# A change to a kernel

A Trainium2 kernel in raw Bass. Each change is traced through the code before it is run; then its result is given, and at the end why.

## The inputs

The reference program's inputs, by name, type and shape:

~~~text
x: float32 [16, 256, 128]
ctx_1024: float32 [16, 64, 128]
L0_xattn_Wq: float32 [128, 128]
L0_xattn_bq: float32 [128]
L0_xattn_Wk: float32 [128, 128]
L0_xattn_bk: float32 [128]
L0_xattn_Wv: float32 [128, 128]
L0_xattn_bv: float32 [128]
L0_xattn_Wo: float32 [128, 128]
L0_xattn_bo: float32 [128]
L0_ffn_Wr: float32 [128, 8]
L0_ffn_br: float32 [8]
L0_ffn_W1: float32 [8, 128, 512]
L0_ffn_b1: float32 [8, 512]
L0_ffn_W2: float32 [8, 512, 128]
L0_ffn_b2: float32 [8, 128]
~~~

## The kernel

This version passes the check below. Parts that the changes do not touch are left out, as marked.

~~~python
import numpy as np
import concourse.bass as bass
from concourse import mybir
from contextlib import ExitStack
F32 = mybir.dt.float32
F32R = mybir.dt.float32r
U32 = mybir.dt.uint32
ALU = mybir.AluOpType
ACT = mybir.ActivationFunctionType
AX_X = mybir.AxisListType.X
P = 128
HEADS = 16
SLOTS = 4
EPS = 1e-5
_WIDTHS = [("ident", P), ("wq_t", P), ("wk_t", P), ("wr", 8), ("bq_col", 1), ("bk_col", 1), ("head_mask", SLOTS),
           ("half_mask", 2), ("max_rows", 2), ("v_fill", 32), ("wv_t", P), ("wo_t", P),
           ("bv_rep", P), ("bo_row", P), ("br_row", 8)]
COL = {}
_at = 0
for _name, _w in _WIDTHS:
    COL[_name] = (_at, _at + _w)
    _at += _w
CONST_W = _at
FIRST_W = COL["wv_t"][0]
def xattn_moe_kernel(nc, x, ctx_t, consts, experts, out):
    B, TOK, D = x.shape
    KEYS = ctx_t.shape[2]
    QT = TOK // P
    HD = D // HEADS
    FC = 4
    F = FC * P
    NE = experts.shape[0]
    HALF = P // 2
    GROUPS = 4
    PAIRS = HEADS // 2
    SCALE = 1.0 / float(np.sqrt(np.float32(HD)))
    assert D == P and QT == 2 and 2 * KEYS == P and HD == 8 and SLOTS == 4 and B == 16
    with ExitStack() as ctx:
        def sb(name, shape, dt=F32):
            return ctx.enter_context(nc.sbuf_tensor(name, shape, dt))
        def psum(name):
            return ctx.enter_context(nc.psum_tensor(name, [P, 2, TOK], F32))
        def sem(name):
            return ctx.enter_context(nc.semaphore(name))
        QB = 3
# ... lines 46 to 48 left out
        minus_half = sb("minus_half", [P, QT])
        minus_one = sb("minus_one", [P, QT])
        eps_sb = sb("eps_sb", [P, QT])
        zeros = sb("zeros", [P, TOK])
        table_in = sb("table_in", [P, QT])
        stats1 = sb("stats1", [P, 2, QT, 6])
        mv1 = sb("mv1", [P, B, QT, 2])
        rstd1 = sb("rstd1", [P, B, QT, 1])
        ve1 = sb("ve1", [P, B, QT, 1])
        nm1 = sb("nm1", [P, B, QT, 1])
        shift1 = sb("shift1", [P, B, QT, 1])
        stats2 = sb("stats2", [P, 2, QT, 6])
        mv2 = sb("mv2", [P, 2, QT, 2])
        rstd2 = sb("rstd2", [P, 2, QT, 1])
        ve2 = sb("ve2", [P, 2, QT, 1])
        xn1 = sb("xn1", [P, B, QT, D])
        xn1_t = sb("xn1_t", [P, TOK])
        q_parts = sb("q_parts", [P, 2, 2, TOK], F32R)
        q_stack = sb("q_stack", [P, QB, SLOTS, TOK], F32R)
        k_parts = sb("k_parts", [P, 2, B * KEYS], F32R)
        k_stack = sb("k_stack", [P, SLOTS, B * KEYS])
        k_all = sb("k_all", [P, SLOTS, B * KEYS], F32R)
        k_diag = sb("k_diag", [P, SLOTS, B, 2, KEYS], F32R)
        v_all = sb("v_all", [P, B, PAIRS, 2 * HD, 2])
        negmax = sb("negmax", [P, 2, QT, HEADS])
        negmax_t = sb("negmax_t", [HEADS, 2, TOK], F32R)
        probs_t = sb("probs_t", [P, PAIRS, TOK])
        heads_sb = sb("heads_sb", [P, 2, TOK])
        numer = sb("numer", [P, 2, TOK])
        denom = sb("denom", [P, 2, TOK])
        inv_sum = sb("inv_sum", [P, TOK])
        attn_t = sb("attn_t", [P, TOK])
        bo_all = sb("bo_all", [P, D])
        x_bo = sb("x_bo", [P, 2, QT, D])
        x1 = sb("x1", [P, 4, QT, D])
        x1_b2 = sb("x1_b2", [P, 2, QT, D])
        xn2 = sb("xn2", [P, 2, QT, D])
        xn2_t = sb("xn2_t", [P, 3, TOK])
        tok_sum = sb("tok_sum", [P, 2])
        route = sb("route", [1, NE])
        route_top = sb("route_top", [1, 8])
        expert_id = sb("expert_id", [1, 2, 8], U32)
        EW = F + FC + F + D
        ew = sb("ew", [P, 3, EW])
        hid_t = sb("hid_t", [P, 2, FC, TOK])
        y_sb = sb("y_sb", [P, 2, QT, D])
        bank_a, bank_b, bank_c, bank_d, bank_e, bank_f, bank_g, bank_q = [psum(f"bank_{k}") for k in "abcdefgq"]
        MAX_BANK = [bank_a, bank_b, bank_c, bank_d]
        SCORE_BANK = [bank_e, bank_f, bank_a, bank_b]
        UP_BANK = [bank_c, bank_d]
        def const(name):
            a, b = COL[name]
            return cst[:, a:b]
        def const_col(name, k):
            a = COL[name][0] + k
            return cst[:, a:a + 1]
        def b1_of(par, c):
            return ew[:, par, F + c:F + c + 1]
        def w2_of(par, c):
            return ew[:, par, F + FC + c * D:F + FC + (c + 1) * D]
        def b2_of(par):
            return ew[:, par, F + FC + F:EW]
        def flat(bank):
            return bank.rearrange("p a t -> p (a t)")
        XLOADS = [0, 1, 2, 4, 10, B]
        PIECE = 4
        CLOADS = [0, 4, 8, B]
        STATS_AT = {-3: (0,), -2: (1,), 0: (2, 3), 1: (4, 5), 2: (6, 7), **{t: (t + 5,) for t in range(3, B - 5)}}
        SCALE_AT = {-3: ((0, 1),), -2: ((1, 2),), 0: ((2, 3),), 1: ((3, 4),), 2: ((4, 6),), 3: ((6, 8),),
                    **{t: ((t + 4, t + 5),) for t in range(4, B - 4)}}
        XN_AT = {1: (3,), 2: (4,), 3: (5,), 4: (6, 7), **{t: (t + 3,) for t in range(5, B - 3)}}
        LATE = 1
        ENDING = 2
        VLATE = 4
        FILLERS = {3: 2}
        RAMP = 5
        def late(n):
            return n < LATE
        def ending(n):
            return n >= ENDING
        ON_DVE = 2
        x_in = [sem(f"x_in{k}") for k in range(len(XLOADS) - 1)]
        cst_in = [sem(f"cst_in{k}") for k in range(2)]
        ctx_in = [sem(f"ctx_in{k}") for k in range(len(CLOADS) - 1)]
        kstack_in = [sem(f"kstack_in{k}") for k in range(3)]
        qstack_in = [sem(f"qstack_in{k}") for k in range(QB)]
        max_in = [sem(f"max_in{k}") for k in range(QB)]
        up_in = [sem(f"up_in{k}") for k in range(3)]
        down_in = [sem(f"down_in{k}") for k in range(3)]
        y_out = [sem(f"y_out{k}") for k in range(2)]
        numer_in = sem("numer_in")
        denom_in = sem("denom_in")
        qzero_done = sem("qzero_done")
        qzero_pool = sem("qzero_pool")
        klo_done = sem("klo_done")
        kall_dve = sem("kall_dve")
        kzero_dve = sem("kzero_dve")
        xn1_dve = sem("xn1_dve")
        bo_done = sem("bo_done")
        st1_raw = sem("st1_raw")
        st1_done = sem("st1_done")
        max_done = sem("max_done")
        qlo_done = sem("qlo_done")
        inv_done = sem("inv_done")
        x1_done = sem("x1_done")
        st2_raw = sem("st2_raw")
        st2_done = sem("st2_done")
        route_done = sem("route_done")
        top_done = sem("top_done")
        id_done = sem("id_done")
        y_done = sem("y_done")
        khi_done = sem("khi_done")
        kall_act = sem("kall_act")
        v_act = sem("v_act")
        xn1_act = sem("xn1_act")
        xn1t_done = sem("xn1t_done")
        qhi_done = sem("qhi_done")
        maxt_done = sem("maxt_done")
        hid_done = sem("hid_done")
        exp_done = sem("exp_done")
        heads_out = sem("heads_out")
        xn2t_done = sem("xn2t_done")
        k_proj = sem("k_proj")
        v_proj = sem("v_proj")
        bv_proj = sem("bv_proj")
        tr1_done = sem("tr1_done")
        q_proj = sem("q_proj")
        smax_done = sem("smax_done")
        tmax_done = sem("tmax_done")
        s_done = sem("s_done")
        pv_done = sem("pv_done")
        o_proj = sem("o_proj")
        tr2_done = sem("tr2_done")
        logit_done = sem("logit_done")
        up_done = sem("up_done")
        down_done = sem("down_done")
        zeros_set = sem("zeros_set")
        half_set = sem("half_set")
        kzero_pool = sem("kzero_pool")
        nm1_done = sem("nm1_done")
        shift1_done = sem("shift1_done")
        kdiag_done = sem("kdiag_done")
        vfill_done = sem("vfill_done")
        ve1_done = sem("ve1_done")
        rstd1_done = sem("rstd1_done")
        ve2_done = sem("ve2_done")
        rstd2_done = sem("rstd2_done")
        xn2_done = sem("xn2_done")
        xn2_dve = sem("xn2_dve")
        attn_done = sem("attn_done")
        xbo_done = sem("xbo_done")
        x1b2_done = sem("x1b2_done")
        STEPS = range(-3, B + 6)
        def maxt_bank(n):
            return bank_d if n < RAMP else bank_f
        LAST = B - 1
        def due(t, k):
            return [n for n in range(B) if n + k - (n == LAST and k >= 2) == t]
        def split2(n):
            return max(n + 1 - (B - 2), 0)
        def up_bank(n, half):
            return (bank_a, bank_b)[half] if n == LAST else UP_BANK[half]
        def down_bank(n):
            return bank_e if n == LAST else bank_g
        def live(n):
            return 0 <= n < B
        KGROUPS = [(0, PIECE), (PIECE, 2 * PIECE), (2 * PIECE, B)]
        def k_bank(g):
            return flat(bank_f) if g == 2 else bank_g[:, 1, :]
        def k_cols(g):
            return slice(KGROUPS[g][0] * KEYS, KGROUPS[g][1] * KEYS)
        def v_bank(c):
            return bank_g[:, c // 3, :]
        def cols_of(c):
            return slice(c * PIECE * KEYS, (c + 1) * PIECE * KEYS)
        block = ctx.enter_context(nc.Block())
        @block.sync
        def _(sp):
            def load_x(k):
                a, b = XLOADS[k], XLOADS[k + 1]
                sp.dma_start(x_sb[:, a:b], x[a:b].rearrange("b (p q) d -> p b q d", q=QT)).then_inc(x_in[k], 16)
# ... lines 230 to 233 left out
            def stack_k(g):
                cols = k_cols(g)
                if g == 0:
                    sp.wait_ge(kzero_dve, 1)
                else:
                    sp.wait_ge(kzero_pool, 1)
                sp.wait_ge(khi_done, g + 1)
                for row in range(2):
                    sp.dma_start(k_stack[row::4, :, cols], k_parts[:, 0, cols].bitcast(F32)
                                 ).then_inc(kstack_in[g], 16)
                sp.wait_ge(klo_done, g + 1)
                sp.dma_start(k_stack[2::4, :, cols], k_parts[:, 1, cols].bitcast(F32)).then_inc(kstack_in[g], 16)
            def stack_q_high(n):
                buf = n % QB
                sp.wait_ge(qhi_done, n + 1)
                if n <= 1:
                    sp.wait_ge(qzero_done, n + 1)
                if n == 2:
                    sp.wait_ge(qzero_pool, 1)
                if n >= QB:
                    sp.wait_ge(s_done, GROUPS * (n - QB + 1))
                for row in (0, 2):
                    sp.dma_start(q_stack[row::4, buf].bitcast(F32), q_parts[:, n % 2, 0, :].bitcast(F32)
                                 ).then_inc(qstack_in[buf], 16)
            def stack_q_low(n):
                buf = n % QB
                sp.wait_ge(qlo_done, n + 1)
                sp.dma_start(q_stack[1::4, buf].bitcast(F32), q_parts[:, n % 2, 1, :].bitcast(F32)
                             ).then_inc(qstack_in[buf], 16)
            def stack_max(n):
                buf = n % QB
                sp.wait_ge(maxt_done, n + 1)
                if n >= QB:
                    sp.wait_ge(s_done, GROUPS * (n - QB + 1))
                sp.dma_start(q_stack[3::32, buf].bitcast(F32), negmax_t[:, n % 2, :].bitcast(F32)
                             ).then_inc(max_in[buf], 16)
            def split_heads(n):
                sp.wait_ge(heads_out, n + 1)
                if n >= 2:
                    sp.wait_ge(inv_done, n - 1)
                sp.dma_start(denom[:, n % 2], heads_sb[1::2]).then_inc(denom_in, 16)
                if n >= 2:
                    sp.wait_ge(attn_done, n - 1)
                sp.dma_start(numer[:, n % 2], heads_sb[0::2]).then_inc(numer_in, 16)
            def load_expert(n):
                buf = n % 3
                sp.wait_ge(id_done, n + 1)
                if n >= 3:
                    sp.wait_ge(down_done, n - 2)
                    sp.wait_ge(x1b2_done, n - 2)
                e = sp.value_load(expert_id[0:1, n % 2, 0:1], min_val=0, max_val=NE - 1)
                for a, b, landed in ((0, F + FC, up_in), (F + FC, EW, down_in)):
                    sp.dma_start(ew[:, buf, a:b], experts[bass.ds(e, 1), :, a:b].rearrange("o p c -> p (o c)")
                                 ).then_inc(landed[buf], 16)
            def store_y(n):
                par = n % 2
                sp.wait_ge(y_done, n + 1)
                sp.dma_start(out[n:n + 1].rearrange("b (p q) d -> p (b q d)", q=QT),
                             y_sb[:, par].rearrange("p q d -> p (q d)")).then_inc(y_out[par], 16)
            for t in STEPS:
                for n in due(t, 6):
                    store_y(n)
                if live(t - 2) and t - 2 < LAST:
                    split_heads(t - 2)
                if live(t + 1) and t < RAMP:
                    stack_q_high(t + 1)
                for n in due(t, 4):
# ... lines 301 to 304 left out
                if live(t):
                    stack_max(t)
                if live(t + 1) and t >= RAMP:
                    stack_q_high(t + 1)
                if live(t + 1):
# ... lines 310 to 325 left out
        def _(pool):
# ... lines 327 to 331 left out
            def zero_q():
                nc.gpsimd.memset(q_stack[:, 2].bitcast(F32), 0.0).then_inc(qzero_pool, 1)
            def scale1(a, b):
                group = slice(a, b)
                def like(c):
                    return c[:].unsqueeze(1).unsqueeze(3).to_broadcast([P, b - a, QT, 1])
# ... lines 338 to 350 left out
            def norm2(n):
# ... lines 352 to 359 left out
                if n >= 2:
                    pool.wait_ge(tr2_done, n - 1)
                for q in range(1 if split2(n) else QT):
                    nc.gpsimd.tensor_scalar(xn2[:, par, q, :], x1[:, n % 4, q, :], mv2[:, par, q, 0:1],
                                            rstd2[:, par, q, :], ALU.subtract, ALU.mult).then_inc(xn2_done, 1)
            def diag_k(c, h):
                some = slice(PIECE * c, PIECE * (c + 1))
                pool.wait_ge(kstack_in[min(c, 2)], 16 * 3)
                nc.gpsimd.tensor_scalar(k_diag[:, :, some, h, :],
                                        k_stack[:, :, cols_of(c)].rearrange("p s (b k) -> p s b k", k=KEYS),
                                        const_col("half_mask", h), const_col("max_rows", h), ALU.mult, ALU.add
                                        ).then_inc(kdiag_done, 1)
            def fill_v(c):
                mine = v_all[:, PIECE * c:PIECE * (c + 1)].rearrange("p b c r k -> p (b c) (r k)")
                nc.gpsimd.tensor_copy(mine, const("v_fill").unsqueeze(1).to_broadcast([P, PIECE * PAIRS, 32])
                                      ).then_inc(vfill_done, 1)
            def add_bo(n):
                if n == 0:
                    pool.wait_ge(bo_done, 1)
                if n >= 2:
                    pool.wait_ge(x1_done, n - 1)
                nc.gpsimd.tensor_tensor(x_bo[:, n % 2], x_sb[:, n],
                                        bo_all[:].unsqueeze(1).to_broadcast([P, QT, D]), ALU.add
                                        ).then_inc(xbo_done, 1)
            def normalise_heads(n):
                pool.wait_ge(inv_done, n + 1)
                pool.wait_ge(numer_in, 16 * (n + 1))
                if n >= 1:
                    pool.wait_ge(o_proj, n)
                nc.gpsimd.tensor_tensor(attn_t[:], numer[:, n % 2], inv_sum[:], ALU.mult).then_inc(attn_done, 1)
            def add_b2(n):
                pool.wait_ge(down_in[n % 3], 16 * (n // 3 + 1))
                if n >= 2:
                    pool.wait_ge(y_done, n - 1)
                nc.gpsimd.tensor_tensor(x1_b2[:, n % 2], x1[:, n % 4], b2_of(n % 3).unsqueeze(1).to_broadcast([P, QT, D]),
                                        ALU.add).then_inc(x1b2_done, 1)
            pool.wait_ge(half_set, 3)
            for t in STEPS:
                if t == 0:
                    pool.wait_ge(xn1_dve, 2 * QT)
                    zero_q()
                    fill_v(0)
                    diag_k(0, 0)
                    diag_k(0, 1)
                if t == 1:
                    fill_v(1)
                if t == 2:
                    fill_v(2)
                    fill_v(3)
                if live(t - 3) and t - 3 < LAST:
                    normalise_heads(t - 3)
                for n in due(t, 5):
                    if RAMP < t < LAST + 2:
                        add_b2(n)
                for a, b in SCALE_AT.get(t, ()):
                    scale1(a, b)
                for n in due(t, 2):
                    add_bo(n)
                if live(t - 3) and t - 3 < LAST:
                    norm2(t - 3)
                for n in due(t, 5):
                    if t <= RAMP or t >= LAST + 2:
                        add_b2(n)
                if t == LAST + 2:
                    norm2(LAST)
                if t == 1:
                    diag_k(1, 0)
                    diag_k(1, 1)
                if t in (5, 6, 7, 8):
                    diag_k((t - 1) // 2, (t - 1) % 2)
        @block.scalar
        def _(act):
            act.dma_start(cst[:, 0:FIRST_W], consts[:, 0:FIRST_W]).then_inc(cst_in[0], 16)
            act.dma_start(cst[:, FIRST_W:], consts[:, FIRST_W:]).then_inc(cst_in[1], 16)
            for k in (1, 2):
                some = slice(CLOADS[k], CLOADS[k + 1])
                act.dma_start(ctx_sb[:, some], ctx_t[some].rearrange("b p k -> p b k")).then_inc(ctx_in[k], 16)
            act.wait_ge(half_set, 1)
            nc.scalar.activation(table_in[:], minus_half[:], ACT.Exp)
            def high_k(g):
                act.wait_ge(k_proj, g + 1)
                nc.scalar.activation(k_parts[:, 0, k_cols(g)], k_bank(g), ACT.Identity, bias=const("bk_col")
                                     ).then_inc(khi_done, 1)
            def place_k(c, slots):
                act.wait_ge(khi_done, min(c, 2) + 1)
                for m in slots:
                    nc.scalar.activation(k_all[:, m, cols_of(c)], k_parts[:, 0, cols_of(c)].bitcast(F32), ACT.Copy,
                                         scale=const_col("head_mask", m)).then_inc(kall_act, 1)
            def v_of(c):
                act.wait_ge(v_proj, max(c + 1, 4) if c >= 2 else c + 1)
                act.wait_ge(vfill_done, c + 1)
                for h in range(2):
                    rows = slice(HALF * h, HALF * (h + 1))
                    mine = v_all[rows, PIECE * c:PIECE * (c + 1)].rearrange("p b c r k -> p (b c) r k")
                    nc.scalar.copy(mine[:, :, HD * h:HD * (h + 1), 0],
                                   v_bank(c)[rows].rearrange("p (c d) -> p c d", d=HD)).then_inc(v_act, 1)
            def normalise_x(n):
                act.wait_ge(shift1_done, n + 1 - ON_DVE)
                for q in range(QT):
                    nc.scalar.activation(xn1[:, n, q, :], x_sb[:, n, q, :], ACT.Identity, bias=shift1[:, n, q, :],
                                         scale=rstd1[:, n, q, :]).then_inc(xn1_act, 1)
            def high_q(n):
                par = n % 2
                act.wait_ge(q_proj, n + 1)
                if n >= 2:
                    act.wait_ge(qstack_in[(n - 2) % QB], 48 * ((n - 2) // QB + 1))
                    act.wait_ge(smax_done, n - 1)
                nc.scalar.activation(q_parts[:, par, 0, :], bank_q[:, 1, :], ACT.Identity,
                                     bias=const("bq_col")).then_inc(qhi_done, 1)
            def exp_group(n, g):
                act.wait_ge(s_done, GROUPS * n + g + 1)
                if g == 0 and n >= 1:
                    act.wait_ge(pv_done, n)
                nc.scalar.activation(probs_t[:, 2 * g:2 * g + 2, :], SCORE_BANK[g][:], ACT.Exp,
                                     scale=SCALE).then_inc(exp_done, 1)
            def copy_heads(n):
                act.wait_ge(pv_done, n + 1)
                if n >= 1:
                    act.wait_ge(numer_in, 16 * n)
                    act.wait_ge(denom_in, 16 * n)
                nc.scalar.copy(heads_sb[:], bank_a[:] if n == LAST else bank_g[:]).then_inc(heads_out, 1)
            def xn2_transposed(n):
                par = n % 2
                act.wait_ge(tr2_done, n + 1)
                if n >= 2:
                    act.wait_ge(logit_done, n - 1)
                if n >= 3:
                    act.wait_ge(up_done, 2 * (n - 2))
                nc.scalar.activation(xn2_t[:, n % 3, :], bank_f[:, 0, :], ACT.Identity,
                                     accum_out=tok_sum[:, par:par + 1]).then_inc(xn2t_done, 1)
            def max_transposed(n):
                par = n % 2
                act.wait_ge(tmax_done, n + 1)
                if n >= 2:
                    act.wait_ge(max_in[(n - 2) % QB], 16 * ((n - 2) // QB + 1))
                nc.scalar.copy(negmax_t[:, par, :], maxt_bank(n)[0:HEADS, 0, :]).then_inc(maxt_done, 1)
            def xn1_transposed(n):
                act.wait_ge(tr1_done, n + 1)
                if n >= 1:
                    act.wait_ge(q_proj, n)
                nc.scalar.copy(xn1_t[:], bank_e[:, 0, :]).then_inc(xn1t_done, 1)
            def relu(n, half):
                if half == 0:
                    act.wait_ge(up_in[n % 3], 16 * (n // 3 + 1))
                    if n >= 2:
                        act.wait_ge(down_done, n - 1)
                for c in (2 * half, 2 * half + 1):
                    act.wait_ge(up_done, 2 * n + half + 1)
                    nc.scalar.activation(hid_t[:, n % 2, c, :], up_bank(n, half)[:, c % 2, :], ACT.Relu,
                                         bias=b1_of(n % 3, c)).then_inc(hid_done, 1)
            for t in STEPS:
                if t == -2:
                    high_k(0)
                    place_k(0, (3,))
                if live(t - 4) and not late(t - 4) and not ending(t - 4):
                    xn2_transposed(t - 4)
                if live(t - 2) and t - 2 != LAST:
                    copy_heads(t - 2)
                if live(t + 1) and t < RAMP:
                    xn1_transposed(t + 1)
                    high_q(t + 1)
                if t == 0:
                    high_k(1)
                if live(t - 4) and late(t - 4):
                    xn2_transposed(t - 4)
                if live(t - 1):
                    exp_group(t - 1, 0)
                    exp_group(t - 1, 1)
                if live(t) and t < RAMP:
                    max_transposed(t)
                if live(t - 1):
                    exp_group(t - 1, 2)
                    exp_group(t - 1, 3)
                if t == 0:
                    v_of(0)
                    normalise_x(2)
                    high_k(2)
                    place_k(1, range(SLOTS))
                if t == 1:
                    v_of(1)
                if t == VLATE:
                    v_of(2)
                    v_of(3)
                if live(t + 1) and t >= RAMP:
                    high_q(t + 1)
                if live(t) and t >= RAMP:
                    max_transposed(t)
                for n in due(t, 5):
                    relu(n, 0)
                    if t == LAST + 3:
                        xn2_transposed(LAST)
                    relu(n, 1)
                if t == LAST + 1:
                    copy_heads(LAST)
                for n in XN_AT.get(t, ()):
                    normalise_x(n)
                if live(t + 2) and t >= RAMP - 1:
                    xn1_transposed(t + 2)
                if t in (5, 6):
                    place_k(2, (2 * t - 10, 2 * t - 9))
                if t in (7, 8):
                    place_k(3, (2 * t - 14, 2 * t - 13))
                if live(t - 3) and ending(t - 3) and t - 3 < LAST:
                    xn2_transposed(t - 3)
        @block.tensor
        def _(pe):
            ident = const("ident")
            def keep_busy(bank, times):
                for _ in range(times):
                    nc.tensor.matmul(bank[:, 1, :], zeros[:, 0:P], zeros[:], start=True, stop=True)
            pe.wait_ge(zeros_set, 1)
            keep_busy(bank_f, 4)
            pe.wait_ge(cst_in[0], 16)
            def project_k(g):
                pe.wait_ge(ctx_in[g], 16)
                if g == 1:
                    pe.wait_ge(klo_done, 1)
                if g == 2:
                    pe.wait_ge(bo_done, 1)
                nc.tensor.matmul(k_bank(g), const("wk_t"), ctx_sb[:, KGROUPS[g][0]:KGROUPS[g][1]],
                                 start=True, stop=True).then_inc(k_proj, 1)
            def project_v(c):
                if c == 0:
                    pe.wait_ge(cst_in[1], 16)
                    pe.wait_ge(klo_done, 2)
                if c == 1:
                    pe.wait_ge(klo_done, 2)
                    pe.wait_ge(v_act, 2)
                if c == 2:
                    pe.wait_ge(heads_out, VLATE - 1)
                    pe.wait_ge(x1_done, VLATE - 2)
                for k in range(PIECE):
                    for h in range(2):
                        mm = nc.tensor.matmul(v_bank(c)[HALF * h:HALF * (h + 1), k * HALF:(k + 1) * HALF],
                                              ctx_sb[:, PIECE * c + k, :], const("wv_t")[:, HALF * h:HALF * (h + 1)],
                                              start=True, stop=True, tile_position=(0, HALF * h))
                mm.then_inc(v_proj, 1)
            def project_bv():
                pe.wait_ge(cst_in[1], 16)
                nc.tensor.matmul(bank_f[:, 0, 0:P], const("bv_rep"), const("wo_t"), start=True, stop=True
                                 ).then_inc(bv_proj, 1)
            def scores_for_max(n):
                par = n % 2
                pe.wait_ge(qhi_done, n + 1)
                pe.wait_ge(kall_dve, 1)
                pe.wait_ge(kall_act, 4 * (n // PIECE) + 1)
                if n >= 1:
                    pe.wait_ge(max_done, 4 * n)
                if 1 <= n <= RAMP:
                    pe.wait_ge(maxt_done, n)
                if n >= 2:
                    pe.wait_ge(exp_done, GROUPS * (n - 1))
                if n >= 6:
                    pe.wait_ge(hid_done, 4 * (n - 5))
                for q in range(QT):
                    for tile in range(4):
                        rows = slice(32 * tile, 32 * (tile + 1))
                        mm = nc.tensor.matmul(MAX_BANK[tile][:, q, :], q_parts[rows, par, 0, q * P:(q + 1) * P],
                                              k_all[rows, :, n * KEYS:(n + 1) * KEYS], start=True, stop=True,
                                              tile_position=(32 * tile, 0))
                mm.then_inc(smax_done, 1)
            def heads_product(n):
                if n == LAST:
                    bank = bank_a
                else:
                    bank = bank_g
                if live(n - 4) and n != LAST:
                    pe.wait_ge(y_done, n - 3)
                elif live(n - 2):
                    pe.wait_ge(x1_done, n - 1)
                if 1 <= n < LAST:
                    pe.wait_ge(heads_out, n)
                if n == 0:
                    pe.wait_ge(v_act, 4)
                if n == VLATE - 1:
                    pe.wait_ge(v_act, 8)
                pe.wait_ge(exp_done, GROUPS * (n + 1))
                for c in range(PAIRS):
                    tile, a = c % 4, c // 4
                    mm = nc.tensor.matmul(bank[32 * tile:32 * (tile + 1), a, :],
                                          v_all[:, n, c].rearrange("p r k -> p (r k)"), probs_t[:, c, :],
                                          start=True, stop=True, tile_position=(0, 32 * tile))
                mm.then_inc(pv_done, 1)
            def logits(n):
                par = n % 2
                pe.wait_ge(xn2t_done, n + 1)
                if late(n) and n + 4 < RAMP:
                    pe.wait_ge(qlo_done, n + 6)
                elif live(n + 4):
                    pe.wait_ge(qlo_done, n + 5)
                if n >= 1:
                    pe.wait_ge(route_done, n)
                nc.tensor.matmul(bank_q[0:1, 0, 0:NE], tok_sum[:, par:par + 1], const("wr"),
                                 start=True, stop=True).then_inc(logit_done, 1)
            def scores_t(n):
                buf = n % QB
                pe.wait_ge(qstack_in[buf], 48 * (n // QB + 1))
                pe.wait_ge(max_in[buf], 16 * (n // QB + 1))
                if n < 3 * PIECE:
                    pe.wait_ge(kdiag_done, 2 * (n // PIECE + 1))
                else:
                    pe.wait_ge(kdiag_done, 8)
                if n == 0:
                    pe.wait_ge(klo_done, 3)
                pe.wait_ge(xn1t_done, min(n + 3, B))
                for shalf in range(2):
                    if shalf == 0 and n >= 3:
                        pe.wait_ge(xn2t_done, n - 2)
                    if shalf == 1 and live(n + 1):
                        pe.wait_ge(max_done, 4 * (n + 1) + 2)
                    for low in range(2):
                        for i in range(2):
                            rows = slice(HALF * i, HALF * (i + 1))
                            slot = 2 * shalf + low
                            mm = nc.tensor.matmul(SCORE_BANK[2 * shalf + i][:, low, :],
                                                  k_diag[rows, slot, n].rearrange("p h k -> p (h k)"),
                                                  q_stack[rows, buf, slot, :], start=True, stop=True)
                            if low == 1:
                                mm.then_inc(s_done, 1)
            def project_o(n):
                pe.wait_ge(attn_done, n + 1)
                if n + 1 < LAST:
                    pe.wait_ge(heads_out, n + 2)
                elif n < LAST:
                    pe.wait_ge(y_done, n - 2)
                else:
                    pe.wait_ge(exp_done, GROUPS * B)
                bank = bank_b if n == LAST else bank_g
                for q in range(QT):
                    mm = nc.tensor.matmul(bank[:, 0, q * P:(q + 1) * P], attn_t[:, q * P:(q + 1) * P],
                                          const("wo_t"), start=True, stop=True)
                mm.then_inc(o_proj, 1)
            def project_q(n):
                pe.wait_ge(xn1t_done, n + 1)
                if n >= 1:
                    pe.wait_ge(qlo_done, n)
                if n <= RAMP:
                    if live(n - 6):
                        pe.wait_ge(route_done, n - 5)
                elif live(n - 5):
                    pe.wait_ge(route_done, n - 4)
                nc.tensor.matmul(bank_q[:, 1, :], const("wq_t"), xn1_t[:], start=True, stop=True
                                 ).then_inc(q_proj, 1)
            def transpose_max(n):
                par = n % 2
                pe.wait_ge(max_done, 4 * (n + 1))
                if n >= RAMP:
                    pe.wait_ge(exp_done, GROUPS * (n - 1) + 2)
                for q in range(QT):
                    mm = nc.tensor.transpose(maxt_bank(n)[0:HEADS, 0, q * P:(q + 1) * P], negmax[:, par, q, :], ident)
                mm.then_inc(tmax_done, 1)
            def up(n, half):
                if half == 0:
                    pe.wait_ge(up_in[n % 3], 16 * (n // 3 + 1))
                if live(n + 5):
                    pe.wait_ge(max_done, 4 * (n + 5) + 3 + half)
                elif n == LAST:
                    pe.wait_ge(heads_out, B)
                    pe.wait_ge(x1_done, B)
                else:
                    pe.wait_ge(hid_done, 4 * (n - 1) + 2 * half + 2)
                for c in (2 * half, 2 * half + 1):
                    mm = nc.tensor.matmul(up_bank(n, half)[:, c % 2, :], ew[:, n % 3, c * P:(c + 1) * P],
                                          xn2_t[:, n % 3, :], start=True, stop=True)
                mm.then_inc(up_done, 1)
            def transpose1(n):
                if n < ON_DVE:
                    pe.wait_ge(xn1_dve, QT * (n + 1))
                else:
                    pe.wait_ge(xn1_act, QT * (n + 1 - ON_DVE))
                if live(n - 3):
                    pe.wait_ge(exp_done, GROUPS * (n - 3) + 1)
                if n >= 1:
                    pe.wait_ge(xn1t_done, n)
                for q in range(QT):
                    mm = nc.tensor.transpose(bank_e[:, 0, q * P:(q + 1) * P], xn1[:, n, q, :], ident)
                mm.then_inc(tr1_done, 1)
            def down(n, half):
                if half == 0:
                    pe.wait_ge(down_in[n % 3], 16 * (n // 3 + 1))
                    if live(n + 2) and n + 2 < LAST:
                        pe.wait_ge(x1_done, n + 3)
                    elif n < LAST:
                        pe.wait_ge(x1_done, min(n + 3, LAST))
                        pe.wait_ge(y_done, n)
                pe.wait_ge(hid_done, 4 * n + 2 * half + 2)
                for c in (2 * half, 2 * half + 1):
                    for q in range(QT):
                        mm = nc.tensor.matmul(down_bank(n)[:, 0, q * P:(q + 1) * P],
                                              hid_t[:, n % 2, c, q * P:(q + 1) * P],
                                              w2_of(n % 3, c), start=(c == 0 and q == 0), stop=(c == FC - 1),
                                              skip_group_check=True)
                if half == 1:
                    mm.then_inc(down_done, 1)
            def transpose2(n):
                par = n % 2
                pe.wait_ge(xn2_done, QT * (n + 1) - split2(n))
                if split2(n):
                    pe.wait_ge(xn2_dve, split2(n))
                if live(n + 3) and n + 3 >= RAMP:
                    pe.wait_ge(maxt_done, n + 4)
                elif live(n + 2):
                    pe.wait_ge(exp_done, GROUPS * (n + 2) + 2)
                else:
                    pe.wait_ge(xn2t_done, n)
                for q in range(QT):
                    mm = nc.tensor.transpose(bank_f[:, 0, q * P:(q + 1) * P], xn2[:, par, q, :], ident)
                mm.then_inc(tr2_done, 1)
            for t in STEPS:
                if t == -2:
                    project_k(0)
                    keep_busy(bank_f, 2)
                if live(t):
                    scores_for_max(t)
                if live(t - 4) and not late(t - 4) and not ending(t - 4):
                    transpose2(t - 4)
                if live(t - 2) and t - 2 != LAST:
                    heads_product(t - 2)
                if live(t + 1) and t < RAMP:
                    transpose1(t + 1)
                    project_q(t + 1)
                if t == -1:
                    project_bv()
                if t == 0:
                    project_k(1)
                if t == 3:
                    project_o(0)
                if live(t - 4) and late(t - 4):
                    transpose2(t - 4)
                if live(t - 4) and not late(t - 4) and t - 4 < LAST:
                    logits(t - 4)
                if live(t - 1):
                    scores_t(t - 1)
                if live(t) and t < RAMP:
                    transpose_max(t)
                if t == 0:
                    project_v(0)
                    project_k(2)
                if t == 1:
                    project_v(1)
                if live(t - 3) and 0 < t - 3 < LAST:
                    project_o(t - 3)
                if t == VLATE:
                    project_v(2)
                    project_v(3)
                if t in FILLERS:
                    keep_busy(bank_c, FILLERS[t])
                if live(t - 4) and late(t - 4):
                    logits(t - 4)
                if live(t + 1) and t >= RAMP:
                    project_q(t + 1)
                if live(t) and t >= RAMP:
                    transpose_max(t)
                for n in due(t, 5):
                    up(n, 0)
                    up(n, 1)
                if t == LAST + 2:
                    project_o(LAST)
                if t == LAST + 3:
                    transpose2(LAST)
                    logits(LAST)
                if t == LAST + 1:
                    heads_product(LAST)
                if live(t + 2) and t >= RAMP - 1:
                    transpose1(t + 2)
                for n in due(t, 5):
                    down(n, 0)
                    down(n, 1)
                if live(t - 3) and ending(t - 3) and t - 3 < LAST:
                    transpose2(t - 3)
        @block.vector
        def _(dve):
            nc.vector.memset(k_stack[:, :, 0:4 * KEYS], 0.0).then_inc(kzero_dve, 1)
            nc.vector.memset(q_stack[:, 0].bitcast(F32), 0.0).then_inc(qzero_done, 1)
            def low_k(g):
                dve.wait_ge(khi_done, g + 1)
                nc.vector.scalar_tensor_tensor(
                    out=k_parts[:, 1, k_cols(g)], in0=k_bank(g), scalar=const("bk_col"),
                    in1=k_parts[:, 0, k_cols(g)].bitcast(F32), op0=ALU.add, op1=ALU.subtract).then_inc(klo_done, 1)
            def place_k():
                dve.wait_ge(khi_done, 1)
                for m in range(3):
                    st = nc.vector.tensor_scalar(k_all[:, m, cols_of(0)], k_parts[:, 0, cols_of(0)].bitcast(F32),
                                                 const_col("head_mask", m), None, ALU.mult)
                st.then_inc(kall_dve, 1)
            def add_bias_rows():
                dve.wait_ge(bv_proj, 1)
                nc.vector.tensor_tensor(bo_all[:], bank_f[:, 0, 0:P], const("bo_row"), ALU.add).then_inc(bo_done, 1)
            def normalise_x(n):
                dve.wait_ge(rstd1_done, n + 1)
                for q in range(QT):
                    nc.vector.tensor_scalar(xn1[:, n, q, :], x_sb[:, n, q, :], mv1[:, n, q, 0:1],
                                            rstd1[:, n, q, :], ALU.subtract, ALU.mult).then_inc(xn1_dve, 1)
            def add_y(n):
                par = n % 2
                dve.wait_ge(down_done, n + 1)
                dve.wait_ge(x1b2_done, n + 1)
                if n >= 2:
                    dve.wait_ge(y_out[par], 16 * (n // 2))
                nc.vector.tensor_tensor(y_sb[:, par], down_bank(n)[:, 0, :].rearrange("p (q d) -> p q d", q=QT),
                                        x1_b2[:, par], ALU.add).then_inc(y_done, 1)
            def reduce_max(n, tiles):
                par = n % 2
                if tiles[0] == 0:
                    dve.wait_ge(smax_done, n + 1)
                    if n >= 2:
                        dve.wait_ge(tmax_done, n - 1)
                for tile in tiles:
                    nc.vector.tensor_reduce(negmax[:, par, :, SLOTS * tile:SLOTS * (tile + 1)],
                                            MAX_BANK[tile][:].rearrange("p q (s k) -> p q s k", k=KEYS),
                                            AX_X, ALU.max, negate=True).then_inc(max_done, 1)
            def route_logits(n):
                dve.wait_ge(logit_done, n + 1)
                if n >= 1:
                    dve.wait_ge(id_done, n)
                nc.vector.scalar_tensor_tensor(out=route[:], in0=bank_q[0:1, 0, 0:NE], scalar=1.0 / TOK,
                                               in1=const("br_row")[0:1], op0=ALU.mult, op1=ALU.add
                                               ).then_inc(route_done, 1)
            def route_best(n):
                dve.wait_ge(route_done, n + 1)
                nc.vector.max(route_top[:], route[:]).then_inc(top_done, 1)
                dve.wait_ge(top_done, n + 1)
                if n >= 2:
                    dve.wait_ge(up_in[(n - 2) % 3], 16 * ((n - 2) // 3 + 1))
                nc.vector.max_index(expert_id[:, n % 2, :], route_top[:], route[:]).then_inc(id_done, 1)
            def add_x1(n):
                par = n % 2
                dve.wait_ge(o_proj, n + 1)
                dve.wait_ge(xbo_done, n + 1)
                if n >= 4:
                    dve.wait_ge(x1b2_done, n - 3)
                bank = bank_b if n == LAST else bank_g
                nc.vector.tensor_tensor(x1[:, n % 4], bank[:, 0, :].rearrange("p (q d) -> p q d", q=QT),
                                        x_bo[:, par], ALU.add).then_inc(x1_done, 1)
            def stats2_of(n):
                par = n % 2
                dve.wait_ge(x1_done, n + 1)
                for q in range(QT):
                    st = nc.vector.bn_stats(stats2[:, par, q, :], x1[:, n % 4, q, :])
                st.then_inc(st2_raw, 1)
                dve.wait_ge(st2_raw, n + 1)
                if n >= 2:
                    dve.wait_ge(xn2_done, QT * (n - 1))
                for q in range(QT):
                    st = nc.vector.bn_aggr(mv2[:, par, q, :], stats2[:, par, q, :])
                st.then_inc(st2_done, 1)
            def stats1_of(n):
                par = n % 2
                for k, first in enumerate(XLOADS[:-1]):
                    if n == first:
                        dve.wait_ge(x_in[k], 16)
                for q in range(QT):
                    st = nc.vector.bn_stats(stats1[:, par, q, :], x_sb[:, n, q, :])
                st.then_inc(st1_raw, 1)
                dve.wait_ge(st1_raw, n + 1)
                for q in range(QT):
                    st = nc.vector.bn_aggr(mv1[:, n, q, :], stats1[:, par, q, :])
                st.then_inc(st1_done, 1)
            def low_q(n):
                par = n % 2
                dve.wait_ge(qhi_done, n + 1)
                if n >= 2:
                    dve.wait_ge(qstack_in[(n - 2) % QB], 48 * ((n - 2) // QB + 1))
                nc.vector.scalar_tensor_tensor(
                    out=q_parts[:, par, 1, :], in0=bank_q[:, 1, :], scalar=const("bq_col"),
                    in1=q_parts[:, par, 0, :].bitcast(F32), op0=ALU.add, op1=ALU.subtract
                ).then_inc(qlo_done, 1)
            def invert_sums(n):
                dve.wait_ge(denom_in, 16 * (n + 1))
                if n >= 1:
                    dve.wait_ge(attn_done, n)
                nc.vector.reciprocal(inv_sum[:], denom[:, n % 2]).then_inc(inv_done, 1)
            def normalise_heads(n):
                dve.wait_ge(inv_done, n + 1)
                dve.wait_ge(numer_in, 16 * (n + 1))
                dve.wait_ge(o_proj, n)
                nc.vector.tensor_tensor(attn_t[:], numer[:, n % 2], inv_sum[:], ALU.mult).then_inc(attn_done, 1)
            def norm2_second(n):
                par = n % 2
                dve.wait_ge(rstd2_done, n + 1)
                dve.wait_ge(tr2_done, n - 1)
                nc.vector.tensor_scalar(xn2[:, par, 1, :], x1[:, n % 4, 1, :], mv2[:, par, 1, 0:1],
                                        rstd2[:, par, 1, :], ALU.subtract, ALU.mult).then_inc(xn2_dve, 1)
            for t in STEPS:
# ... lines 944 to 962 left out
                if t == LAST + 3:
                    route_logits(LAST)
                    route_best(LAST)
                if live(t + 1) and 0 <= t < RAMP:
                    low_q(t + 1)
                if t == 0:
# ... lines 969 to 980 left out
                if live(t - 4) and late(t - 4):
                    route_logits(t - 4)
                    route_best(t - 4)
                if live(t + 1) and t >= RAMP:
                    low_q(t + 1)
                for n in STATS_AT.get(t, ()):
# ... lines 987 to 993 left out
_ARGS = ["x", "ctx_t", "consts", "experts"]
def kernel(**inputs):
# ... lines 996 to 999 left out
    B, TOK, D = x.shape
    KEYS = ctx.shape[1]
    W1, W2 = a["L0_ffn_W1"], a["L0_ffn_W2"]
    NE, _, F = W1.shape
    HD = D // HEADS
# ... lines 1005 to 1039 left out
    for name in _ARGS:
        v = np.ascontiguousarray(arrays[name])
        in_map[f"in_{name}"] = v
        args.append(nc.dram_tensor(f"in_{name}", v.shape, mybir.dt.from_np(v.dtype), kind="ExternalInput").ap())
    args.append(nc.dram_tensor("out_y", x.shape, F32, kind="ExternalOutput").ap())
# ... lines 1045 to 1048 left out
~~~

## The check

Each version is built for the chip and then run in the instruction-level simulator with its race detector on. The run must end, and the outputs must be finite and agree with the reference within bounds. A version can fail by a data race, a semaphore race, a deadlock, NaN or inf, wrong values, a read of memory that it has not written, or a refusal by the build. The simulator fills memory that was never written with NaN and refuses most reads of bytes that still belong to an earlier tile. The race detector takes semaphore waits and drains, with what follows from them, as order. Queue order serves between TensorE's matmuls and transposes, except in the row-tile case below; on another engine it does not order a compute instruction's write after an earlier compute instruction's read, whatever the distance. It also counts as data races, when nothing orders them, two engines on one PSUM bank and 32-partition quadrant, reads included; two matmuls from different row tiles of one tiling mode into one bank and quadrant; and two Pool instructions in which different Q7 cores both read or both write the same 16 partitions, the cores being counted from each operand's start partition. A wait on an engine's compute instruction covers its earlier compute instructions. Most reads of SBUF or PSUM bytes last written under another tensor's name are refused, padding included.

## Change 1, to the kernel above

~~~diff
--- before.py
+++ after.py
@@ -119,8 +119,8 @@
         XN_AT = {1: (3,), 2: (4,), 3: (5,), 4: (6, 7), **{t: (t + 3,) for t in range(5, B - 3)}}
         LATE = 1
         ENDING = 2
-        VLATE = 4
-        FILLERS = {3: 2}
+        V_AT = {1: 1, 2: 2, 3: 3}
+        FILLERS = {1: 2, 2: 1, 3: 1, 4: 2}
         RAMP = 5
         def late(n):
             return n < LATE
@@ -446,7 +446,7 @@
                     nc.scalar.activation(k_all[:, m, cols_of(c)], k_parts[:, 0, cols_of(c)].bitcast(F32), ACT.Copy,
                                          scale=const_col("head_mask", m)).then_inc(kall_act, 1)
             def v_of(c):
-                act.wait_ge(v_proj, max(c + 1, 4) if c >= 2 else c + 1)
+                act.wait_ge(v_proj, c + 1)
                 act.wait_ge(vfill_done, c + 1)
                 for h in range(2):
                     rows = slice(HALF * h, HALF * (h + 1))
@@ -535,11 +535,8 @@
                     normalise_x(2)
                     high_k(2)
                     place_k(1, range(SLOTS))
-                if t == 1:
-                    v_of(1)
-                if t == VLATE:
-                    v_of(2)
-                    v_of(3)
+                if t in V_AT:
+                    v_of(V_AT[t])
                 if live(t + 1) and t >= RAMP:
                     high_q(t + 1)
                 if live(t) and t >= RAMP:
@@ -585,9 +582,8 @@
                 if c == 1:
                     pe.wait_ge(klo_done, 2)
                     pe.wait_ge(v_act, 2)
-                if c == 2:
-                    pe.wait_ge(heads_out, VLATE - 1)
-                    pe.wait_ge(x1_done, VLATE - 2)
+                if c >= 2:
+                    pe.wait_ge(heads_out, c - 1)
                 for k in range(PIECE):
                     for h in range(2):
                         mm = nc.tensor.matmul(v_bank(c)[HALF * h:HALF * (h + 1), k * HALF:(k + 1) * HALF],
@@ -631,8 +627,8 @@
                     pe.wait_ge(heads_out, n)
                 if n == 0:
                     pe.wait_ge(v_act, 4)
-                if n == VLATE - 1:
-                    pe.wait_ge(v_act, 8)
+                if n in (1, 2):
+                    pe.wait_ge(v_act, 4 + 2 * n)
                 pe.wait_ge(exp_done, GROUPS * (n + 1))
                 for c in range(PAIRS):
                     tile, a = c % 4, c // 4
@@ -775,8 +771,12 @@
                     transpose2(t - 4)
                 if live(t - 2) and t - 2 != LAST:
                     heads_product(t - 2)
+                if t == 0:
+                    keep_busy(bank_e, 1)
                 if live(t + 1) and t < RAMP:
                     transpose1(t + 1)
+                    if 2 <= t < RAMP - 1:
+                        keep_busy(bank_f, 1)
                     project_q(t + 1)
                 if t == -1:
                     project_bv()
@@ -790,18 +790,17 @@
                     logits(t - 4)
                 if live(t - 1):
                     scores_t(t - 1)
+                if t == 0:
+                    keep_busy(bank_e, 2)
                 if live(t) and t < RAMP:
                     transpose_max(t)
                 if t == 0:
                     project_v(0)
                     project_k(2)
-                if t == 1:
-                    project_v(1)
+                if t in V_AT:
+                    project_v(V_AT[t])
                 if live(t - 3) and 0 < t - 3 < LAST:
                     project_o(t - 3)
-                if t == VLATE:
-                    project_v(2)
-                    project_v(3)
                 if t in FILLERS:
                     keep_busy(bank_c, FILLERS[t])
                 if live(t - 4) and late(t - 4):
~~~

### Trace

1. The hunks in order.
- `VLATE = 4` becomes `V_AT = {1: 1, 2: 2, 3: 3}`. `FILLERS` gains entries at t=1, 2 and 4, and its count at t=3 falls from 2 to 1 (bank_c).
- `v_of`: the wait becomes `v_proj >= c + 1`.
- ACT loop: v_of(1), v_of(2), v_of(3) run at t=1, 2, 3 (bank_g, v_all, `v_act`).
- `project_v`: for c >= 2 the waits `heads_out >= 3` and `x1_done >= 2` become `heads_out >= c - 1`.
- `heads_product`: `v_act` waits are now 6 at n=1 and 8 at n=2, replacing 8 at n=3.
- PE loop: fillers on bank_e at t=0 (1, then 2) and on bank_f at t=2, 3; project_v(2) and project_v(3) move to t=2 and t=3.

2. Bank geometry. Each `psum(name)` is [128, 2, 256] fp32, so 2 x 256 x 4 = 2048 bytes per partition, exactly one bank. `v_bank(c)` is `bank_g[:, c // 3, :]`: half 0 for c=0, 1, 2 and half 1 for c=3. Both halves lie in the same bank and the same quadrants. The Trainium skill's PSUM page says that two engines in one bank and quadrant collide even at disjoint columns, reads against reads included.

3. Does a bank_e filler at t=0 meet an ACT read? `keep_busy` writes `bank_e[:, 1, :]`; ACT reads `bank_e[:, 0, :]` in xn1_transposed. The first filler follows project_q(0) at t=-1, which waited `xn1t_done >= 1`, so the read for n=0 is over. The later two follow project_q(1), which waited `xn1t_done >= 2`. ACT's next read of bank_e needs transpose1(2), issued at t=1. Its operand `zeros` is covered by `pe.wait_ge(zeros_set, 1)`.

4. Does the bank_f filler meet exp_group(·, 1)? At t=2, heads_product(0) comes before it and waits `exp_done >= 4`, which covers every exp of image 0. At t=3, heads_product(1) waits 8. Scores for the next image are written by scores_t later on the same queue. The early DVE reads of bank_f (add_bias_rows, low_k(2)) are behind `klo_done >= 3`, waited in scores_t(0) at t=1. Nothing overwrites a live result, and each following matmul there starts afresh.

5. The bank_c fillers at t=1..4 sit after transpose_max(t), whose wait is `max_done >= 4 * (t + 1)`: 8, 12, 16, 20. Thus DVE's read of MAX_BANK[2] for image t has ended. UP_BANK first uses bank_c at t=5. The fillers use the full array and precede row-tiled products in another tiling mode.

6. V chunk 1 at t=1: project_v(1) waits `klo_done >= 2` and `v_act >= 2`, so low_k(1) and v_of(0) have left bank_g. v_of(1) raises `v_act` to 4, and heads_product(0) at t=2 waits for 4.

7. V chunk 2 at t=2: heads_product(0) writes bank_g, copy_heads(0) reads it, and project_v(2) waits `heads_out >= 1`. v_of(2) waits `v_proj >= 3` and `vfill_done >= 3`; Pool fills chunks 2 and 3 at t=2. `v_act` reaches 6. heads_product(1) at t=3 waits for 6 before overwriting bank_g. No add_x1 exists yet: o_proj is still 0. This chunk closes.

8. V chunk 3 at t=3. PE order: scores_for_max(3), heads_product(1), transpose1(4), filler, project_q(4), project_o(0), scores_t(2), transpose_max(3), project_v(3), filler. project_o(0) waits `attn_done >= 1` and `heads_out >= 2` and writes `bank_g[:, 0, :]`. DVE's add_x1(0) waits `o_proj >= 1` and reads that half. project_v(3) then writes `bank_g[:, 1, :]` after only `heads_out >= 2`. Is add_x1(0)'s read over by then? The removed line `pe.wait_ge(x1_done, VLATE - 2)` used to provide that order at t=4.

9. Could another wait stand in? Between project_o(0) and project_v(3), PE waits on qstack_in, max_in, kdiag_done, `xn1t_done >= 5`, `max_done >= 14` and `max_done >= 16`. The first four groups do not follow from x1_done(0): qstack_in for n=2 needs `qhi_done >= 3`, `qzero_pool >= 1` and `qlo_done >= 3`, and the others need ACT, Pool or SP work for the maxima, keys and x. The DVE counts would cover add_x1(0) only if DVE issued it before the last reduce_max(3).

10. The DVE loop lines that place add_x1 and reduce_max are left out. The printed PE order constrains them at t=4: transpose_max(4) waits `max_done >= 20` and stands before project_o(1), which raises o_proj to 2. An add_x1(1) ahead of any reduce_max(4) would block DVE and the passing kernel would stop. So add_x1(t-3) follows all of reduce_max(t) at t=4. Only t=3, where project_o(0) is early, permits a special placement ahead. With the ordinary placement, max_done 16 says nothing about add_x1(0).

11. The other side of the same window: v_of(3) on ACT at t=3 reads `bank_g[:, 1, :]` after `v_proj >= 4`. It too has no wait on x1_done, so ACT's read and DVE's read of bank_g can coincide. The first PE wait on `x1_done >= 1` is in heads_product(2) at t=4, after project_v(3). DVE's add_x1(0) waits o_proj and xbo_done, and neither depends on `v_proj >= 4`.

12. Is there a cycle? ACT t=3 runs copy_heads(1) before v_of(3), so `heads_out >= 2` is met; `v_act` 8 is produced before PE's t=4 wait. attn_done(0) comes from Pool with numer_in and inv_done, neither needing v_of(3). v_all chunk 3 is written before its use at n=12 and ordered by `v_act >= 8` at n=2. No stop appears in the printed lines. The bytes in half 0 are also kept, since `start` clears bits, not data.

13. Weighing: fillers, chunks 1 and 2, v_act counts and liveness close. The remaining place is project_v(3), with v_of(3), against add_x1(0) in bank_g at t=3, where the x1_done wait is gone. Only an unprinted early placement of add_x1(0) would close it, and the order forced at t=4 speaks against that. The forecast is a PSUM bank conflict reported as a data race.

Verdict before the run: it fails with a data race (chance of passing: 24 in 100).

### Result

The version failed with a data race.

~~~text
PsumBankConflict: PSUM bank conflict (core 0): DVE READ(bank_g) and the earlier PE WRITE(bank_g) both use PSUM bank 6, partitions 0-31, and nothing orders them: the earlier instruction is PE instruction #146 and engine DVE is only synchronized with PE instructions through #129.
Prior Instruction I-1961 :  PE Matmult out=[dt.float32@bank_g_set+448:[[512, 64], [1, 64]]] in=[dt.float32@cst_set+434:[[954, 128], [1, 64]], dt.float32@ctx_sb_set+960:[[1024, 128], [1, 64]]] start_tensor_calc=True stop_tensor_calc=True tile_size=(128, 64) tile_position=(0, 0) 
Current Instruction I-3214 : DVE TensorTensor wait:S[xbo_done]>=1 out=[dt.float32@x1_set:[[1024, 128], [1, 256]]] in=[dt.float32@bank_g_set:[[512, 128], [1, 256]], dt.float32@x_bo_set:[[512, 128], [1, 256]]] op=AluOpType.add  update:S[x1_done]++1
~~~

## Trying a fix

Steps 8 and 11 found this fault. The earlier PE write, `bank_g_set+448` from `ctx_sb_set+960`, is `project_v(3)`, k=3, h=0; the current DVE read with `xbo_done>=1` is `add_x1(0)`. The repair restores `x1_done` order before `project_v(3)`, which also puts `v_of(3)` behind that read.

~~~diff
--- before.py
+++ after.py
@@ -585,4 +585,6 @@
                 if c >= 2:
                     pe.wait_ge(heads_out, c - 1)
+                if c == 3:
+                    pe.wait_ge(x1_done, 1)
                 for k in range(PIECE):
                     for h in range(2):
~~~

`project_v(3)` now follows `add_x1(0)`, and `v_of(3)` follows it through `v_proj >= 4`. `heads_product(2)` waits `v_act >= 8` before the next use of the bank. `project_o(0)` precedes the new wait, so the read can start. The risk is a stop if left-out DVE lines place `add_x1(0)` behind work of t=4; the kernel's old wait for `x1_done >= 2` at t=4 makes that unlikely. Chunk 2 needs no such wait. Chance of passing: 90 in 100.

The patched version passed the check.

The run confirms that `pe.wait_ge(x1_done, 1)` orders `project_v(3)` after DVE's read and that the left-out DVE lines reach `add_x1(0)` without a stop. The patched version was not run on a chip. The patch cures the fault and keeps every moved chunk and filler. It gives up the overlap of `project_v(3)`, and of the PE work queued after it, with `add_x1(0)`. No hunk of the change was tested alone.

## Why change 1 failed

The deciding rule is that two engines conflict by PSUM bank and quadrant, not by address. It stands in the message and in the Trainium skill's PSUM page, which measures a TensorE write against a VectorE read as `PSUM_COLLISION` with mostly wrong data read, even at disjoint columns. A chip run whose accesses overlap would be harmed (not run). Before the change, `pe.wait_ge(x1_done, VLATE - 2)` protected chunks 2 and 3 at t=4.

The trace in hindsight. Steps 8 and 9 decided it: the dropped `x1_done` wait, and no substitute among the waits that PE still makes. Step 10 rested on left-out DVE lines and inferred the placement of `add_x1(0)` from t=4; the message settles that nothing ordered it with `project_v(3)`. Its words "Only t=3" are false: from t=5 on, `transpose_max(t)` stands after `project_o(t - 3)`, and `scores_t(t - 1)` before it waits for only two of the four `reduce_max(t)` counts, so the PE order printed permits an `add_x1` ahead of the last `reduce_max(t)` there too. The verdict did not rest on those words. Step 11 named a second conflict, `v_of(3)` on ACT reading bank_g beside `add_x1(0)` on DVE. The message does not report it. The patched version lacks it, since `v_of(3)` waits for `v_proj >= 4`, which now follows `x1_done >= 1`. The closures on fillers, chunks 1 and 2 and deadlock agree with the patched version passing under the same fillers and `v_act` counts.

To carry over. When a matmul into one half of a PSUM bank is moved earlier and its waits are rewritten, list every read or write of that bank by another engine in the same quadrants, the other half included, and check that the remaining waits order each one before or after the matmul.
